# A change to a kernel

A Trainium2 kernel in raw Bass. Each change is traced through the code before it is run; then its result is given, and at the end why.

## The inputs

From the reference program:

~~~python
kernel_name = 'mk_perceiver_d2_seqx_r2_dd84e4'
~~~

The reference program's inputs, by name, type and shape:

~~~text
x: float32 [1, 512, 512]
ctx_1024: float32 [1, 8192, 512]
pos_BxS2: int32 [1, 8192]
mask_Bx1xSxS2_ik1: int32 [1, 1, 512, 8192]
L0_xattn_Wv: float32 [32, 32]
L0_xattn_Wk: float32 [32, 32]
L0_xattn_Wq: float32 [32, 32]
L0_xattn_Wo: float32 [512, 512]
L0_xattn_bo: float32 [512]
L0_attn_in_proj_w: float32 [512, 2048]
L0_attn_conv_w: float32 [1024, 4]
L0_attn_conv_b: float32 [1024]
L0_attn_x_proj_w: float32 [1024, 64]
L0_attn_dt_proj_w: float32 [32, 1024]
L0_attn_dt_proj_b: float32 [1024]
L0_attn_A_log: float32 [1024, 16]
L0_attn_D: float32 [1024]
L0_attn_out_proj_w: float32 [1024, 512]
L0_attn_ln_g: float32 [512]
L0_attn_ln_b: float32 [512]
L0_ffn_gate_w: float32 [8, 512]
L0_ffn_gate_bias: float32 [8]
L0_ffn_Wu: float32 [8, 2048, 512]
L0_ffn_bu: float32 [8, 2048]
L0_ffn_Wd: float32 [8, 512, 2048]
L0_ffn_bd: float32 [8, 512]
L0_ffn_sWu: float32 [2048, 512]
L0_ffn_sbu: float32 [2048]
L0_ffn_sWd: float32 [512, 2048]
L0_ffn_sbd: float32 [512]
L1_xattn_Wq: float32 [512, 512]
L1_xattn_Wk: float32 [512, 512]
L1_xattn_Wv: float32 [512, 512]
L1_xattn_Wo: float32 [512, 512]
L1_xattn_bo: float32 [512]
L1_attn_slope_rate: float32 [8, 1, 1]
L1_attn_qkvu_w: float32 [2048, 512]
L1_attn_qkvu_b: float32 [2048]
L1_attn_out_w: float32 [512, 512]
L1_attn_out_b: float32 [512]
L1_attn_theta: float32 [8, 1, 64]
L1_ffn_w_qkv: float32 [512, 1536]
L1_ffn_w_o: float32 [512, 512]
L1_ffn_g1: float32 [512]
L1_ffn_b1: float32 [512]
L1_ffn_wg: float32 [512, 8]
L1_ffn_w1: float32 [8, 512, 2048]
L1_ffn_bb1: float32 [8, 2048]
L1_ffn_w2: float32 [8, 2048, 512]
L1_ffn_bb2: float32 [8, 512]
L1_ffn_g2: float32 [512]
L1_ffn_b2: float32 [512]
~~~

## The kernel

This version passes the check below. Parts that the changes do not touch are left out, as marked.

~~~python
from contextlib import ExitStack
import concourse.bass as bass
from concourse import mybir
F32 = mybir.dt.float32
F32R = mybir.dt.float32r
BF16 = mybir.dt.bfloat16
F8 = mybir.dt.float8e4
I32 = mybir.dt.int32
ALU = mybir.AluOpType
ACT = mybir.ActivationFunctionType
AXIS_X = mybir.AxisListType.X
P = 128
T = 512
D = 512
S2 = 8192
TT = T // P
DT = D // P
H = 16
DH = D // H
E = 8
# ... lines 21 to 30 left out
NST = 16
DTR = 32
GT = DIN // P
NH = 4
LH = 8
LD = D // LH
FU = 4
NU = FF // (FU * P)
# ... lines 39 to 43 left out
        self.ctx = ctx
        self.live, self.old, self.cleared = [], [], []
        self.ntmp = 0
        self.ident = self.sbuf(ctx, "ident", [P, P], F32)
        self.ident_big = self.sbuf(ctx, "ident_big", [P, P], BF16)
        self.ones = self.sbuf(ctx, "ones", [P, P], F32)
        self.x = self.sbuf(ctx, "x", [P, TT, D], F32)
        self.xnT = self.sbuf(ctx, "xnT", [P, DT, T], F32)
        self.psum = ctx.enter_context(nc.psum_tensor("psum", [P, 8, 512], F32))
    def bank(self, n):
        return self.psum[:, n, :]
    def sbuf(self, ctx, name, shape, dt):
        self.ntmp += 1
        return ctx.enter_context(self.nc.sbuf_tensor(f"{name}_{self.ntmp}", shape, dt))
    def sem(self, name, keep=False):
        self.ntmp += 1
        s = self.nc.alloc_semaphore(name=f"{name}_{self.ntmp}")
        if not keep:
            self.live.append(s)
        return s
# ... lines 64 to 73 left out
def matmuls(e, out, terms, start=True, stop=True):
    ins = None
    for n, (lhsT, rhs) in enumerate(terms):
        ins = e.matmul(out, lhsT, rhs, start=start and n == 0, stop=stop and n == len(terms) - 1)
    return ins
# ... lines 79 to 81 left out
    s_x, s_zero = k.sem("s_x_loaded"), k.sem("s_ident_cleared")
    with k.nc.Block() as block:
        @block.sync
        def _(e):
            e.dma_start(k.x[:], k.i["x"].rearrange("o (i p) d -> p (o i) d", p=P)).then_inc(s_x, 16)
            e.wait_ge(s_x, 16)
            k.clear_old(e)
# ... lines 89 to 107 left out
        self.s_root = k.sem("s_ln_root")
        self.s_scaled = k.sem("s_ln_scaled")
        self.s_rec = k.sem("s_ln_rec")
        self.s_rows = k.sem("s_ln_rows")
# ... lines 112 to 121 left out
    def act_root(self, a):
        a.wait_ge(self.s_var, 1)
        a.activation(self.rstd[:], self.rstd[:], ACT.Sqrt).then_inc(self.s_root, 1)
# ... lines 125 to 151 left out
    def dve_turned(self, v, dst, gain=None):
# ... lines 153 to 175 left out
        norm = Norm(k, ctx)
# ... lines 177 to 182 left out
        s_out = [k.sem("s_k1v1_stored") for _ in range(2)]
        s_cxhi, s_cxlo, s_mask = k.sem("s_cx_hi"), k.sem("s_cx_lo"), k.sem("s_mask_k")
        s_kmm, s_khi, s_klo = k.sem("s_k_mm"), k.sem("s_k_hi"), k.sem("s_k_lo")
        s_vmm, s_vcp = k.sem("s_v_mm"), k.sem("s_v_copied")
# ... lines 187 to 271 left out
            def _(e):
                e.memset(m4[:], 0.0).then_inc(s_clear, 1)
# ... lines 274 to 354 left out
        self.part = [k.sbuf(ctx, f"q_{n}", [P, DT, T], F32R) for n in ("hi", "lo")]
        self.s_mm, self.s_hi, self.s_lo = k.sem("s_q_mm"), k.sem("s_q_hi"), k.sem("s_q_lo")
        self.s_out = k.sem("s_q_stored")
# ... lines 358 to 395 left out
    s_v = [k.sem("s_v") for _ in range(2)]
# ... lines 397 to 407 left out
    s_maskq, s_proj, s_xadd = k.sem("s_mask_q_done"), k.sem("s_proj"), k.sem("s_x_added")
# ... lines 409 to 575 left out
            def head_rows(h):
                g = slice(DH * (h % 4), DH * (h % 4) + DH)
                e.wait_ge(s_head, h + 1)
                e.activation(attT[g, h // 4, :], misc[0:DH, :], ACT.Copy).then_inc(s_att, 1)
                if h % 4 == 0 and h > 0:
                    e.wait_ge(s_rec, 2 * (h // 4))
                e.activation(den4[g, :], misc[DH:2 * DH, :], ACT.Copy).then_inc(s_att, 1)
# ... lines 583 to 736 left out
                    def _(e):
                        q.sp(e)
                        k.clear_old(e)
                    @block.tensor
                    def _(e):
                        q.pe(e, lambda c: [(m4[:], k.xnT[:, c, :])])
                    @block.scalar
                    def _(e):
                        q.act(e)
                    @block.vector
                    def _(e):
                        q.dve(e)
# ... lines 749 to 771 left out
                    def _(e):
                        e.dma_start(wq3[:], k.i["L1_xattn_WqT3"].rearrange("(k p) (h n) -> p k h n", p=P, n=QROWS)
                                    ).then_inc(s_wq3, 16)
                        e.dma_start(x_rows, k.x[:]).then_inc(s_kept, 16)
                        q.sp(e)
                        e.wait_ge(s_kept, 16)
                        k.clear_old(e)
# ... lines 779 to 788 left out
                    def _(e):
                        norm.act_root(e)
                        e.wait_ge(s_wq3, 16)
                        for c in range(DT):
                            e.activation(wq[:, c, :].rearrange("p (h n) -> p h n", n=DH), wq3[:, c, :, 0:DH], ACT.Copy
                                         ).then_inc(s_wq, 1)
                        q.act(e)
                    @block.tensor
                    def _(e):
                        norm.pe_turn(e, xn)
                        e.wait_ge(s_wq, DT)
                        e.wait_ge(norm.s_xT, DT)
                        q.pe(e, lambda c: [(wq[:, d, c * P:(c + 1) * P], k.xnT[:, d, :]) for d in range(DT)])
# ... lines 802 to 811 left out
        xn = k.sbuf(ctx, "xn", [P, TT, D], F32)
# ... lines 813 to 817 left out
        first, second = Norm(k, ctx), Norm(k, ctx)
        s_w = [k.sem("s_in_proj") for _ in range(DT)]
        s_c, s_pad = k.sem("s_cols"), k.sem("s_padded")
        s_whi, s_wlo, s_wlo3 = k.sem("s_w_hi"), k.sem("s_w_lo"), k.sem("s_w_lo_last")
        s_xhi, s_xlo = k.sem("s_x_hi"), k.sem("s_x_lo")
        s_proj, s_taken, s_conv, s_silu = k.sem("s_proj"), k.sem("s_u_taken"), k.sem("s_conv"), k.sem("s_silu")
# ... lines 824 to 836 left out
            def _(e):
                for c in range(DT - 1):
                    e.wait_ge(s_whi, c + 1)
                    e.tensor_tensor(w_part[1][:, c, :], w[:, c, :], w_part[0][:, c, :].bitcast(F32), ALU.subtract
                                    ).then_inc(s_wlo, 1)
                for b in range(3):
                    e.memset(up[b][:, 0:PAD], 0.0).then_inc(s_pad, 1)
# ... lines 844 to 925 left out
        s_w = k.sem("s_scanw")
# ... lines 927 to 931 left out
            def _(e):
                e.dma_start(xp[:], k.i["L0_attn_x_proj_w"].rearrange("(k p) n -> p k n", p=P)).then_inc(s_w, 16)
                e.dma_start(dtw[:], k.i["L0_attn_dt_proj_w"]).then_inc(s_w, 16)
                e.dma_start(dtb[:], k.i["L0_attn_dt_proj_bC"]).then_inc(s_w, 16)
                e.dma_start(dcol[:], k.i["L0_attn_DC"]).then_inc(s_w, 16)
                e.dma_start(a[:], k.i["L0_attn_A_log"].rearrange("(k p) n -> p k n", p=P)).then_inc(s_w, 16)
                k.clear_old(e)
# ... lines 939 to 999 left out
    last = GT * NST
# ... lines 1001 to 1004 left out
        s_h, s_c, s_sum, s_y, s_z = k.sem("s_states"), k.sem("s_c_states"), k.sem("s_y_sum"), k.sem("s_y"), k.sem("s_yz")
# ... lines 1006 to 1015 left out
            def _(e):
                e.dma_start(k.xnT[:], out_w[:, 0:DT, :]).then_inc(s_half, 16)
                k.clear_old(e)
            @block.scalar
            def _(e):
                for n in range(last):
                    if n >= n_da:
                        e.wait_ge(s_h, n - n_da + 1)
                    m, st = divmod(n, NST)
                    e.activation(da(n), delta[:, m, :], ACT.Exp, scale=a[:, m, st:st + 1]).then_inc(s_da, 1)
            @block.gpsimd
            def _(e):
                for step in range(GT * per):
                    m, g = divmod(step, per)
                    if step >= n_db:
                        e.wait_ge(s_sum, NH * (step - n_db + 1))
                    e.tensor_tensor(db[step % n_db][:], du[:, m, :].unsqueeze(1).to_broadcast([P, NH, T]),
                                    bc[0][:, g * NH:(g + 1) * NH, :], ALU.mult).then_inc(s_db, 1)
# ... lines 1034 to 1060 left out
            def _(e):
                for n in range(last):
                    m, st = divmod(n, NST)
                    if st == 0 and m >= 2:
                        e.wait_ge(s_y, m - 1)
                    e.wait_ge(s_c, n + 1)
                    e.matmul(y(m), k.ident[:], db_of(n), start=st == 0, stop=st == NST - 1).then_inc(s_sum, 1)
# ... lines 1068 to 1089 left out
                def _(e):
                    e.dma_start(w[:], out_w[:, DT:, :]).then_inc(s_w, 16)
                    k.clear_old(e)
                @block.tensor
                def _(e):
                    e.wait_ge(s_half, 16)
                    e.wait_ge(s_w, 16)
                    for i in range(TT):
                        rows = slice(i * P, (i + 1) * P)
                        matmuls(e, k.bank(i), [(zs[:, c, rows], k.xnT[:, c, :]) for c in range(DT)] +
                                [(zs[:, c, rows], w[:, c - DT, :]) for c in range(DT, GT)]).then_inc(s_mm, 1)
                @block.vector
                def _(e):
                    for i in range(TT):
                        e.wait_ge(s_mm, i + 1)
                        e.tensor_tensor(k.x[:, i, :], k.x[:, i, :], k.bank(i), ALU.add).then_inc(s_x, 1)
# ... lines 1106 to 1108 left out
GRP = 4
# ... lines 1110 to 1131 left out
        self.k, self.to, self.w_gate, self.bias_row, self.softmax = k, routes, w_gate, bias_row, softmax
        self.s = k.sbuf(tmp, "scores", [P, TT, E], F32)
        self.before = k.sbuf(tmp, "before", [P, E, E], F32)
# ... lines 1135 to 1146 left out
        self.first = k.sbuf(tmp, "spill_first", [P, E], F32)
        self.spread = k.sbuf(tmp, "spread", [P, E, E], F32)
        self.at = k.sbuf(tmp, "slot_of_expert", [P, TT, E], F32)
# ... lines 1150 to 1169 left out
        g.affine_select(out=self.before[:], in_=self.before[:], compare_op=ALU.is_gt, fill=0.0, base=0,
                        pattern=[[1, E], [-1, E]], channel_multiplier=0).then_inc(self.s_const, 1)
        g.affine_select(out=self.tri[:], in_=self.tri[:], compare_op=ALU.is_gt, fill=0.0, base=0,
                        pattern=[[1, P]], channel_multiplier=-1).then_inc(self.s_const, 1)
# ... lines 1174 to 1181 left out
        both = self.sel[2]
# ... lines 1183 to 1316 left out
        self.part = [k.sbuf(tmp, f"up_bias_{n}", [P, P], F32R) for n in ("hi", "lo")]
        self.down_part = [k.sbuf(tmp, f"down_bias_{n}", [E, D], F32R) for n in ("hi", "lo")]
        self.s_mm, self.s_hi, self.s_lo = k.sem("s_bias_mm"), k.sem("s_bias_hi"), k.sem("s_bias_lo")
        self.s_out = k.sem("s_bias_stored")
# ... lines 1321 to 1342 left out
        self.src, self.part = src, part
# ... lines 1344 to 1352 left out
def sparse_experts(k, ctx, rows, route, bias, up_w, down_w, func, acc, pick, spare):
# ... lines 1354 to 1379 left out
    with nc.Block() as block:
# ... lines 1381 to 1535 left out
        def _(e):
# ... lines 1537 to 1569 left out
            for s in range(UNITS + 1):
# ... lines 1571 to 1575 left out
                g, at = divmod(s, GRP * NU)
# ... lines 1577 to 1588 left out
class SharedExpert:
    def __init__(self, k, ctx, up_w, down_w, up_b, down_b, acc, func, scale):
        self.k, self.up_w, self.down_w, self.up_b, self.down_b = k, up_w, down_w, up_b, down_b
        self.acc, self.func, self.scale = acc, func, scale
        self.last = NU * FU
        self.x_part = [k.sbuf(ctx, f"x_{n}", [P, DT, T], F32R) for n in ("hi", "lo")]
        self.raw = [[k.sbuf(ctx, f"{n}_raw", [P, FU, D], F32) for n in ("up", "down")] for _ in range(2)]
        self.part = [[[k.sbuf(ctx, f"{n}_{h}", [P, FU, D], F32R) for h in ("hi", "lo")] for n in ("up", "down")]
                     for _ in range(2)]
# ... lines 1598 to 1657 left out
    def pe_down(self, e, s):
# ... lines 1659 to 1663 left out
        for i in range(TT):
# ... lines 1665 to 1667 left out
            ins = matmuls(e, self.k.bank(i), [(self.h_part[r][a][:, cols], self.part[b][1][c][:, j, :])
# ... lines 1669 to 1694 left out
def l0_experts(k):
    with ExitStack() as outer:
        xn = k.sbuf(outer, "xn", [P, TT, D], F32)
        x_part = [k.sbuf(outer, f"x_rows_{n}", [P, TT, D], F32R) for n in ("hi", "lo")]
        to = Routes(k, outer)
        with ExitStack() as ctx:
# ... lines 1701 to 1708 left out
            bias = BiasRows(k, ctx, cols, down_b)
            rows = Rows(k, xn, x_part)
            ex = SharedExpert(k, ctx, k.i["L0_ffn_sWu"], k.i["L0_ffn_sWd"], up_b, shared_b[:], k.x, ACT.Gelu, 0.1)
            s_w = k.sem("s_moe0")
            with k.nc.Block() as block:
                @block.sync
                def _(e):
                    e.dma_start(up_b[:], k.i["L0_ffn_sbuC"]).then_inc(s_w, 16)
                    e.dma_start(cols[:], k.i["L0_ffn_buC"]).then_inc(s_w, 16)
                    e.dma_start(down_b[:], k.i["L0_ffn_bd"]).then_inc(s_w, 16)
                    e.dma_start(shared_b[:], k.i["L0_ffn_sbd"].rearrange("(o n) -> o n", o=1)).then_inc(s_w, 16)
                    e.dma_start(gw[:], k.i["L0_ffn_gate_wT"].rearrange("(k p) n -> p k n", p=P)).then_inc(s_w, 16)
                    e.dma_start(gb[:], k.i["L0_ffn_gate_bias"].rearrange("(o n) -> o n", o=1)).then_inc(s_w, 16)
# ... lines 1722 to 1725 left out
                def _(e):
                    route.pool(e)
                @block.tensor
                def _(e):
# ... lines 1730 to 1737 left out
                    e.wait_ge(s_w, 96)
# ... lines 1739 to 1741 left out
                def _(e):
# ... lines 1743 to 1752 left out
                    e.wait_ge(s_w, 96)
                    ex.act(e, also)
                @block.vector
                def _(e):
# ... lines 1757 to 1766 left out
                    norm.dve_rows(e, xn, k.x)
                    norm.dve_turned(e, k.xnT)
                    ex.dve_first_split(e)
                    ex.dve_x(e)
                    ex.dve(e, also)
            k.block_over()
        with ExitStack() as ctx:
            pick = k.sbuf(ctx, "pick", [P, TT, GRP * P], F32R)
            sparse_experts(k, ctx, rows, to, bias, k.i["L0_ffn_Wu"], k.i["L0_ffn_Wd"], ACT.Gelu, k.x, pick[:],
                           k.xnT)
PI = 3.141592653589793
MAGIC = 12582912.0
C1 = 6.28125
C2 = 0.0019350051879882812
C3 = 2 * PI - C1 - C2
# ... lines 1782 to 2001 stand in the diff
def causal_projections(k, ctx, xn, v, stack, causal, loads):
    nc, i = k.nc, k.i
    with ExitStack() as tmp:
        w = k.sbuf(tmp, "w_qkv", [P, DT, 3 * D], F32)
        qT = k.sbuf(tmp, "qT", [P, DT, T], F32)
        kT = k.sbuf(tmp, "kT", [P, DT, T], F32)
        part = [k.sbuf(tmp, n, [P, DT, T], F32R) for n in ("part_hi", "part_lo")]
        norm = Norm(k, tmp)
        s_w, s_causal, s_stack = k.sem("s_ffnw"), k.sem("s_causal"), k.sem("s_stack")
        s_qkmm, s_qkcp, s_vmm, s_vcp = k.sem("s_qk_mm"), k.sem("s_qk_copied"), k.sem("s_v_mm"), k.sem("s_v_copied")
        s_hi, s_lo = k.sem("s_part_hi"), k.sem("s_part_lo")
        with nc.Block() as block:
            @block.sync
            def _(e):
                e.dma_start(w[:], i["L1_ffn_w_qkv"].rearrange("(k p) n -> p k n", p=P)).then_inc(s_w, 16)
                for dst, src, sem in loads:
                    e.dma_start(dst, src).then_inc(sem, 16)
                for n in range(2):
                    e.wait_ge(s_lo, n + 1)
                    for r, lo in enumerate(((0, 1, 0), (0, 0, 1))[n]):
                        for g in range(4):
                            e.dma_start(stack[n][r * DH:(r + 1) * DH, g, :, :].bitcast(F32),
                                        part[lo][g * DH:(g + 1) * DH, :, :].bitcast(F32)).then_inc(s_stack, 16)
# ... lines 2025 to 2027 left out
            def _(e):
                e.memset(causal[:], 0.0).then_inc(s_causal, 1)
                e.wait_ge(s_causal, 1)
                e.affine_select(out=causal[:], in_=causal[:], compare_op=ALU.is_ge, fill=NEG_BIG, base=(TT - 1) * P,
                                pattern=[[-1, (TT - 1) * P + T]], channel_multiplier=1)
            @block.tensor
            def _(e):
                norm.pe_turn(e, xn)
                e.wait_ge(norm.s_xT, DT)
                e.wait_ge(s_w, 16)
                for n in range(2 * DT):
# ... lines 2039 to 2041 left out
                    matmuls(e, k.bank(2 + n % 2), [(w[:, c, cols], k.xnT[:, c, :]) for c in range(DT)]
                            ).then_inc(s_qkmm, 1)
                for m in range(TT):
# ... lines 2045 to 2048 left out
                    matmuls(e, k.bank(2 + m % 2), [(k.xnT[:, c, m * P:(m + 1) * P], w[:, c, 2 * D:]) for c in range(DT)]
                            ).then_inc(s_vmm, 1)
            @block.scalar
            def _(e):
                norm.act_root(e)
                for n in range(2 * DT):
                    e.wait_ge(s_qkmm, n + 1)
                    e.activation((qT, kT)[n // DT][:, n % DT, :], k.bank(2 + n % 2), ACT.Copy).then_inc(s_qkcp, 1)
                for m in range(TT):
                    e.wait_ge(s_vmm, m + 1)
                    e.activation(v[:, m, :], k.bank(2 + m % 2), ACT.Copy).then_inc(s_vcp, 1)
# ... lines 2060 to 2072 left out
def causal_heads(k, ctx, v, stack, causal):
# ... lines 2074 to 2080 left out
    s_val, s_att = k.sem("s_values"), k.sem("s_att")
    scale = DH ** -0.5
# ... lines 2083 to 2086 left out
    with nc.Block() as block:
        @block.sync
        def _(e):
            k.clear_old(e)
        @block.tensor
        def _(e):
# ... lines 2093 to 2099 left out
            def turn(n):
# ... lines 2101 to 2104 left out
                for m in range(i + 1):
                    ins = e.transpose(k.bank(3 + n % 3)[:, m * P:(m + 1) * P], s_sb[n % NS][:, m * P:(m + 1) * P],
                                      k.ident[:])
                ins.then_inc(s_turn, 1)
            def values(n):
# ... lines 2110 to 2115 left out
                for m in range(i + 1):
                    for g in range(NG):
                        ins = e.matmul(out[g * DH:(g + 1) * DH, :], v[:, m, (h + g) * DH:(h + g + 1) * DH],
# ... lines 2119 to 2177 left out
def causal_to_routes(k, hh, gain2, x_part, to):
    nc, i = k.nc, k.i
    with ExitStack() as outer:
# ... lines 2181 to 2183 left out
        xn = k.sbuf(outer, "xn", [P, TT, D], F32)
# ... lines 2185 to 2199 left out
        with ExitStack() as ctx:
            norm = Norm(k, ctx)
            route = Router(k, ctx, to, gw, None, True)
            bias = BiasRows(k, ctx, cols, down_b)
            rows = Rows(k, hh, x_part)
            s_proj, s_o, s_xb = k.sem("s_o_mm"), k.sem("s_o_added"), k.sem("s_x_plus_b2")
            with nc.Block() as block:
                @block.sync
                def _(e):
                    bias.sp(e)
                    k.clear_old(e)
                @block.gpsimd
                def _(e):
                    route.pool(e)
# ... lines 2214 to 2226 left out
                def _(e):
                    e.wait_ge(s_small, 7 * 16)
                    bias.act(e)
                    norm.act_root(e)
                    e.wait_ge(norm.s_rows, TT)
                    rows.act(e)
                    route.act(e)
# ... lines 2234 to 2251 left out
def l1_ffn(k):
    nc, i = k.nc, k.i
    with ExitStack() as outer:
# ... lines 2255 to 2257 left out
        to = Routes(k, outer)
        rows, bias = causal_to_routes(k, hh, gain2, x_part, to)
# ... lines 2260 to 2263 left out
        last = Norm(k, outer)
        s_out = [k.sem("s_out") for _ in range(TT)]
        with nc.Block() as block:
            @block.vector
            def _(e):
                last.dve_variance(e, hh)
                last.dve_rows_gained(e, k.x, hh, gain2[:], lambda m: k.x[:, m, :])
            @block.scalar
            def _(e):
                last.act_root(e)
            @block.sync
            def _(e):
                rows = k.out.rearrange("o (i p) d -> p (o i) d", p=P)
                for m in range(TT):
                    e.wait_ge(last.s_rows, m + 1)
                    e.dma_start(rows[:, m, :], k.x[:, m, :]).then_inc(s_out[m], 16)
                for m in range(TT):
                    e.wait_ge(s_out[m], 16)
# ... lines 2282 to 2290 left out
def _laid_out(inputs):
    import numpy as np
    a = {k: np.asarray(v) for k, v in inputs.items()}
    def columns(v):
        return v.reshape(-1, P).T
# ... lines 2296 to 2302 left out
    ctx = a["ctx_1024"][0]
    mask = a["mask_Bx1xSxS2_ik1"][0, 0]
    d = {"x": a["x"], "ctxT": ctx.T, "mask": mask, "maskT": mask.T,
         "ctx_heads": ctx.reshape(KT, P, H, DH).transpose(2, 1, 0, 3).reshape(H, P, KT * DH)}
    for k in ("L0_xattn_Wq", "L0_xattn_Wk", "L0_xattn_bo", "L0_attn_in_proj_w", "L0_attn_conv_w",
              "L0_attn_x_proj_w", "L0_attn_dt_proj_w", "L0_attn_A_log", "L0_attn_out_proj_w", "L0_ffn_bd",
              "L0_ffn_sbd", "L0_ffn_gate_bias", "L1_xattn_bo", "L1_attn_slope_rate", "L1_attn_out_b",
# ... lines 2310 to 2315 left out
    for k in ("L0_attn_ln_g", "L0_attn_ln_b", "L0_attn_conv_b", "L0_attn_dt_proj_b", "L0_attn_D"):
        d[k + "C"] = columns(a[k])
    d["L0_ffn_buC"] = columns(a["L0_ffn_bu"].reshape(-1))
    d["L0_ffn_sbuC"] = columns(a["L0_ffn_sbu"])
    d["L1_ffn_bb1C"] = columns(a["L1_ffn_bb1"].reshape(-1))
    d["L1_xattn_WqT3"] = np.tile(a["L1_xattn_Wq"].T.reshape(D, H, 1, DH), (1, 1, 3, 1)).reshape(D, H * QROWS)
    d["L0_ffn_Wu"] = up(a["L0_ffn_Wu"].transpose(0, 2, 1))
    d["L0_ffn_sWu"] = up(a["L0_ffn_sWu"].T[None])[0]
    d["L0_ffn_Wd"] = down(a["L0_ffn_Wd"].transpose(0, 2, 1))
    d["L0_ffn_sWd"] = down(a["L0_ffn_sWd"].T[None])[0]
    d["L1_ffn_w1"] = up(a["L1_ffn_w1"])
# ... lines 2327 to 2338 stand in the diff
    import concourse.bacc as bacc
    from concourse.bass_utils import run_bass_kernel_spmd
    nc = bacc.Bacc("TRN2", target_bir_lowering=False, num_devices=1)
    arrays, aps = {}, {}
    for name, value in _laid_out(inputs).items():
        value = np.ascontiguousarray(value)
        arrays["in_" + name] = value
        aps[name] = nc.dram_tensor("in_" + name, value.shape, mybir.dt.from_np(value.dtype),
                                   kind="ExternalInput").ap()
    out = nc.dram_tensor("out_x", (1, T, D), F32, kind="ExternalOutput").ap()
# ... lines 2349 to 2351 left out
~~~

## The check

Each version is built for the chip and then run in the instruction-level simulator with its race detector on. The run must end, and the outputs must be finite and agree with the reference within bounds. A version can fail by a data race, a semaphore race, a deadlock, NaN or inf, wrong values, a read of memory that it has not written, or a refusal by the build. The simulator fills memory that was never written with NaN and refuses most reads of bytes that still belong to an earlier tile.

## Change 1, to the kernel above

~~~diff
--- before.py
+++ after.py
@@ -1782,220 +1782,305 @@
 def l1_linear(k):
     nc, i = k.nc, k.i
     with ExitStack() as ctx:
-        w = {n: k.sbuf(ctx, f"w_{n}", [P, DT, c], F32)
-             for n, c in (("q", LH * P), ("k", LH * P), ("v", D), ("u", D), ("o", D))}
-        tab = k.sbuf(ctx, "cos_sin", [P, LH, T], F32)
-        qk = [k.sbuf(ctx, "qk_cat", [P, T], F32) for _ in range(4)]
-        theta = k.sbuf(ctx, "theta", [P, LH], F32)
-        shift = k.sbuf(ctx, "shift", [P, 1], F32)
-        bqk = k.sbuf(ctx, "b_qk", [P, 2, LH], F32)
+        w = {n: k.sbuf(ctx, f"w_{n}", [P, DT, D], F32) for n in "qkuvo"}
+        tab = k.sbuf(ctx, "cos_sin", [P, 2, DT, T], F32)
+        turns = k.sbuf(ctx, "turns", [P, DT, T], F32)
+        q, kk = [k.sbuf(ctx, f"{n}_cos_sin", [P, 2, DT, T], F32) for n in "qk"]
+        theta, slope_c = [k.sbuf(ctx, n, [P, DT], F32) for n in ("theta", "slope_column")]
+        bqk = k.sbuf(ctx, "b_qk", [P, 2, DT], F32)
         bu = k.sbuf(ctx, "b_u", [P, DT], F32)
-        bv = k.sbuf(ctx, "b_v", [1, D], F32)
-        bo = k.sbuf(ctx, "b_o", [1, D], F32)
+        bv, bo = [k.sbuf(ctx, n, [P, D], F32) for n in ("b_v", "b_o")]
         slope = k.sbuf(ctx, "slope", [P, LH], F32)
         v = k.sbuf(ctx, "v", [P, TT, D], F32)
         uT = k.sbuf(ctx, "uT", [P, DT, T], F32)
-        oT = k.sbuf(ctx, "oT", [P, DT, T], F32)
-        tril = k.sbuf(ctx, "tril", [P, TT, T], F32)
+        tril = k.sbuf(ctx, "tril", [P, P], F32)
         idx = k.sbuf(ctx, "idx", [P, T], F32)
-        turns = k.sbuf(ctx, "turns", [P, T], F32)
-        frac = k.sbuf(ctx, "turn_shift", [P, 1], F32)
-        e_sb = [k.sbuf(ctx, "energy", [P, T], F32) for _ in range(3)]
-        mh = [k.sbuf(ctx, "decay", [P, TT, T], F32) for _ in range(2)]
-        xn = k.sbuf(ctx, "xn", [P, TT, D], F32)
+        decay = k.sbuf(ctx, "decay", [P, LH, P], F32)
+        block = k.sbuf(ctx, "head_blocks", [P, P], F32)
+        kt = [k.sbuf(ctx, "k_rows", [P, 2, TT, P], F32) for _ in range(2)]
+        e_sb = [k.sbuf(ctx, "energy", [P, 2, T], F32) for _ in range(2)]
+        kv = k.sbuf(ctx, "kv", [P, 2, TT, P], F32)
+        part = k.sbuf(ctx, "kv_sums", [P, 3, 2, P], F32)
+        state = [k.sbuf(ctx, "state", [P, 2, TT, P], F32) for _ in range(2)]
+        rs = k.sbuf(ctx, "rs", [P, TT], F32)
+        xn = k.sbuf(ctx, "xn_then_gated", [P, TT, D], F32)
+        gated, sq = xn, turns
         norm = Norm(k, ctx)
         s_c = k.sem("s_linc")
-        s_w = {n: k.sem("s_linw_" + n) for n in "uvqko"}
-        s_tril, s_idx, s_shift = k.sem("s_tril"), k.sem("s_idx"), k.sem("s_shift")
+        s_w = {n: k.sem("s_linw_" + n) for n in w}
+        s_tril, s_idx, s_block, s_xb = k.sem("s_tril"), k.sem("s_idx"), k.sem("s_head_blocks"), k.sem("s_x_plus_b")
         s_umm, s_u, s_vmm, s_v = k.sem("s_u_mm"), k.sem("s_u"), k.sem("s_v_mm"), k.sem("s_v")
-        s_ang, s_tab = k.sem("s_angle"), k.sem("s_tab")
-        s_qkmm, s_qksilu, s_qk = k.sem("s_qk_mm"), k.sem("s_qk_silu"), k.sem("s_qk")
-        s_decay, s_emm, s_e, s_val, s_o = (k.sem("s_decay"), k.sem("s_energy_mm"), k.sem("s_energy"),
-                                           k.sem("s_value_mm"), k.sem("s_oT"))
-        s_sq, s_sqmm, s_rs, s_root, s_ou = (k.sem("s_sq"), k.sem("s_sq_mm"), k.sem("s_rs"), k.sem("s_rs_root"),
-                                            k.sem("s_ou"))
-        s_out, s_x = k.sem("s_out_mm"), k.sem("s_x_added")
-        sq, rs = e_sb[0], e_sb[1]
-        def head_rows(h):
-            return slice(LD * (h % 2), LD * (h % 2) + LD)
-        with nc.Block() as block:
-            @block.sync
-            def _(e):
-                e.dma_start(theta[:], i["L1_attn_theta2"]).then_inc(s_c, 16)
-                e.dma_start(bqk[:, 0, :], i["L1_attn_b_q2"]).then_inc(s_c, 16)
-                e.dma_start(bqk[:, 1, :], i["L1_attn_b_k2"]).then_inc(s_c, 16)
+        s_base, s_ang, s_tab, s_decay = k.sem("s_base_angle"), k.sem("s_angle"), k.sem("s_tab"), k.sem("s_decay")
+        s_qkmm, s_silu, s_qk = k.sem("s_qk_mm"), k.sem("s_qk_silu"), k.sem("s_qk")
+        s_tmm, s_kt, s_kvmm, s_kv, s_state = (k.sem("s_k_turned"), k.sem("s_k_rows"), k.sem("s_kv_mm"), k.sem("s_kv"),
+                                              k.sem("s_state"))
+        s_emm, s_e = [k.sem("s_energy_mm") for _ in range(2)], k.sem("s_energy")
+        s_omm, s_o, s_sq, s_ss, s_rs, s_root = (k.sem("s_out_mm"), k.sem("s_gated"), k.sem("s_sq"), k.sem("s_sq_sum"),
+                                                k.sem("s_rs"), k.sem("s_rs_root"))
+        s_proj, s_x = k.sem("s_proj"), k.sem("s_x_added")
+        n_c = 8 * 16
+        def chunk(n):
+            return slice(n * P, (n + 1) * P)
+        def head(ab):
+            return slice(ab * LD, (ab + 1) * LD)
+        def by_chunk(ap):
+            return ap.rearrange("p (j n) -> p j n", n=P)
+        with nc.Block() as blk:
+            @blk.sync
+            def _(e):
+                e.dma_start(theta[:], i["L1_attn_thetaC"]).then_inc(s_c, 16)
+                e.dma_start(bqk[:, 0, :], i["L1_attn_b_qC"]).then_inc(s_c, 16)
+                e.dma_start(bqk[:, 1, :], i["L1_attn_b_kC"]).then_inc(s_c, 16)
                 e.dma_start(bu[:], i["L1_attn_b_uC"]).then_inc(s_c, 16)
-                e.dma_start(bv[:], i["L1_attn_b_v"]).then_inc(s_c, 16)
-                e.dma_start(bo[:], i["L1_attn_out_b"].rearrange("(o n) -> o n", o=1)).then_inc(s_c, 16)
+                e.dma_start(slope_c[:], i["L1_attn_slopeC"]).then_inc(s_c, 16)
                 e.dma_start(slope[:], i["L1_attn_slope_rate"].rearrange("h a b -> (h a b)").partition_broadcast(P)
                             ).then_inc(s_c, 16)
-                for n, key in (("u", "w_uT"), ("v", "w_vT"), ("q", "w_qT2"), ("k", "w_kT2"), ("o", "out_wT")):
+                e.dma_start(bv[:], i["L1_attn_b_v"].partition_broadcast(P)).then_inc(s_c, 16)
+                e.dma_start(bo[:], i["L1_attn_out_b"].partition_broadcast(P)).then_inc(s_c, 16)
+                for n, key in (("q", "w_qT"), ("k", "w_kT"), ("u", "w_uT"), ("v", "w_vT"), ("o", "out_wT")):
                     e.dma_start(w[n][:], i["L1_attn_" + key].rearrange("(k p) n -> p k n", p=P)).then_inc(s_w[n], 16)
                 k.clear_old(e)
-            @block.gpsimd
-            def _(e):
+            @blk.gpsimd
+            def _(e):
+                e.iota(idx[:], [[1, T]], base=0, channel_multiplier=0, allow_small_or_imprecise_dtypes=True
+                       ).then_inc(s_idx, 1)
                 e.memset(tril[:], 1.0).then_inc(s_tril, 1)
                 e.wait_ge(s_tril, 1)
+                e.affine_select(out=tril[:], in_=tril[:], compare_op=ALU.is_ge, fill=0.0, base=0, pattern=[[1, P]],
+                                channel_multiplier=-1).then_inc(s_tril, 1)
+                e.memset(block[:], 0.0).then_inc(s_block, 1)
+                for ab in range(2):
+                    e.wait_ge(s_block, ab + 1)
+                    e.memset(block[head(ab), head(ab)], 1.0).then_inc(s_block, 1)
+                e.wait_ge(norm.s_rows, TT)
+                e.wait_ge(s_c, n_c)
+                e.wait_ge(s_block, 3)
                 for m in range(TT):
-                    e.affine_select(out=tril[:, m, :], in_=tril[:, m, :], compare_op=ALU.is_ge, fill=0.0, base=-m * P,
-                                    pattern=[[1, T]], channel_multiplier=-1).then_inc(s_tril, 1)
-                e.iota(idx[:], [[1, T]], base=0, channel_multiplier=0, allow_small_or_imprecise_dtypes=True
-                       ).then_inc(s_idx, 1)
-                e.wait_ge(s_idx, 1)
-                e.memset(shift[0:LD, :], PI / 2).then_inc(s_shift, 1)
-                e.wait_ge(s_shift, 1)
-                e.memset(shift[LD:, :], 0.0).then_inc(s_shift, 1)
-            @block.tensor
-            def _(e):
-                def project(h):
-                    for n, name in enumerate("qk"):
-                        if h > 0:
-                            e.wait_ge(s_qksilu, 2 * (h - 1) + n + 1)
+                    if m > 0:
+                        e.wait_ge(s_xb, m)
+                    e.tensor_tensor(k.x[:, m, :], k.x[:, m, :], bo[:], ALU.add).then_inc(s_xb, 1)
+            @blk.tensor
+            def _(e):
+                def turn_keys(c):
+                    for n in range(2):
+                        if n == 0:
+                            e.wait_ge(s_qk, 4 * c + 2)
+                        if c > 0:
+                            e.wait_ge(s_kt, 2 * (c - 1) + n + 1)
                         else:
                             e.wait_ge(s_v, TT - 1 + n)
-                        matmuls(e, k.bank(n), [(w[name][:, c, h * P:(h + 1) * P], k.xnT[:, c, :]) for c in range(DT)]
-                                ).then_inc(s_qkmm, 1)
-                def value(h, m):
-                    n = TT * h + m
-                    e.wait_ge(s_e, n + 1)
-                    if h >= 4 and h % 2 == 0 and m == 0:
-                        e.wait_ge(s_o, h - 2)
-                    e.matmul(k.bank(6 + (h // 2) % 2)[head_rows(h), :], v[:, m, h * LD:(h + 1) * LD], e_sb[n % 3][:],
-                             start=m == 0, stop=m == TT - 1, skip_group_check=True).then_inc(s_val, 1)
+                        for j in range(TT):
+                            ins = e.transpose(k.bank(n)[:, chunk(j)], kk[:, n, c, chunk(j)], k.ident[:])
+                        ins.then_inc(s_tmm, 1)
+                def energy(c):
+                    e.wait_ge(s_qk, 4 * c + 4)
+                    if c > 0:
+                        e.wait_ge(s_e, 2 * c)
+                    for j in range(TT):
+                        for n in range(2):
+                            for ab in range(2):
+                                ins = e.matmul(k.bank(2 + ab)[:, chunk(j)], kk[head(ab), n, c, chunk(j)],
+                                               q[head(ab), n, c, chunk(j)], start=n == 0, stop=n == 1)
+                                if j == TT - 1 and n == 1:
+                                    ins.then_inc(s_emm[ab], 1)
+                def keys_values(c):
+                    e.wait_ge(s_kt, 2 * c + 2)
+                    for n in range(2):
+                        if c > 0:
+                            e.wait_ge(s_kv, 2 * (c - 1) + n + 1)
+                        for j in range(TT):
+                            ins = e.matmul(k.bank(4 + n)[:, chunk(j)], kt[c % 2][:, n, j, :], v[:, j, chunk(c)],
+                                           start=True, stop=True)
+                        ins.then_inc(s_kvmm, 1)
+                def output(c):
+                    e.wait_ge(s_state, 7 * (c + 1))
+                    e.wait_ge(s_e, 2 * c + 2)
+                    if c >= 2:
+                        e.wait_ge(s_o, c - 1)
+                        e.wait_ge(s_sq, c - 1)
+                    out = k.bank(6 + c % 2)
+                    for j in range(TT):
+                        for n in range(2):
+                            e.matmul(out[:, chunk(j)], state[c % 2][:, n, j, :], q[:, n, c, chunk(j)], start=n == 0,
+                                     stop=False, skip_group_check=True)
+                        for ab in range(2):
+                            ins = e.matmul(out[head(ab), chunk(j)], v[:, j, c * P + ab * LD:c * P + ab * LD + LD],
+                                           e_sb[c % 2][:, ab, chunk(j)], start=False, stop=True, skip_group_check=True)
+                    ins.then_inc(s_omm, 1)
                 norm.pe_turn(e, xn)
                 e.wait_ge(norm.s_xT, DT)
+                for c in range(DT):
+                    for n, name in enumerate("qk"):
+                        e.wait_ge(s_w[name], 16)
+                        if c > 0:
+                            e.wait_ge(s_silu, 2 * (c - 1) + n + 1)
+                        matmuls(e, k.bank(n), [(w[name][:, d, chunk(c)], k.xnT[:, d, :]) for d in range(DT)]
+                                ).then_inc(s_qkmm, 1)
                 e.wait_ge(s_w["u"], 16)
                 for m in range(DT):
-                    if m >= 2:
+                    if m < 2:
+                        e.wait_ge(s_silu, 2 * DT - 1 + m)
+                    else:
                         e.wait_ge(s_u, m - 1)
-                    matmuls(e, k.bank(m % 2), [(w["u"][:, c, m * P:(m + 1) * P], k.xnT[:, c, :]) for c in range(DT)]
+                    matmuls(e, k.bank(m % 2), [(w["u"][:, d, chunk(m)], k.xnT[:, d, :]) for d in range(DT)]
                             ).then_inc(s_umm, 1)
                 e.wait_ge(s_w["v"], 16)
-                e.wait_ge(s_c, 112)
                 for m in range(TT):
                     if m < 2:
                         e.wait_ge(s_u, DT - 1 + m)
                     else:
                         e.wait_ge(s_v, m - 1)
-                    matmuls(e, k.bank(m % 2), [(k.xnT[:, c, m * P:(m + 1) * P], w["v"][:, c, :]) for c in range(DT)] +
-                            [(k.ones[0:1, :], bv[:])]).then_inc(s_vmm, 1)
-                e.wait_ge(s_w["q"], 16)
-                e.wait_ge(s_w["k"], 16)
-                project(0)
+                    matmuls(e, k.bank(m % 2), [(k.xnT[:, d, chunk(m)], w["v"][:, d, :]) for d in range(DT)]
+                            ).then_inc(s_vmm, 1)
+                energy(0)
+                turn_keys(0)
+                for c in range(DT):
+                    if c + 1 < DT:
+                        turn_keys(c + 1)
+                    keys_values(c)
+                    if c + 1 < DT:
+                        energy(c + 1)
+                    output(c)
+                e.wait_ge(s_sq, DT)
+                for m in range(TT):
+                    ins = matmuls(e, k.bank(2)[:, m:m + 1], [(sq[:, c, chunk(m)], k.ones[:, 0:1]) for c in range(DT)])
+                ins.then_inc(s_ss, 1)
+                e.wait_ge(s_w["o"], 16)
+                e.wait_ge(s_o, DT)
+                for m in range(TT):
+                    matmuls(e, k.bank((0, 1, 4, 5)[m]), [(gated[:, c, chunk(m)], w["o"][:, c, :]) for c in range(DT)]
+                            ).then_inc(s_proj, 1)
+            @blk.scalar
+            def _(e):
+                norm.act_root(e)
+                e.wait_ge(s_c, n_c)
+                e.activation(slope_c[:], slope_c[:], ACT.Exp).then_inc(s_decay, 1)
+                e.wait_ge(s_tril, 2)
                 for h in range(LH):
-                    if h + 1 < LH:
-                        project(h + 1)
-                    e.wait_ge(s_qk, 2 * h + 2)
-                    for m in range(TT):
-                        if h > 0:
-                            e.wait_ge(s_e, TT * (h - 1) + m + 1)
-                        e.matmul(k.bank(2 + m), qk[2 * (h % 2) + 1][:, m * P:(m + 1) * P], qk[2 * (h % 2)][:],
-                                 start=True, stop=True).then_inc(s_emm, 1)
-                        if m > 0:
-                            value(h, m - 1)
-                    value(h, TT - 1)
-                for m in range(DT):
-                    e.wait_ge(s_sq, m + 1)
-                    e.matmul(k.bank(0), k.ones[:], sq[:], start=m == 0, stop=m == DT - 1).then_inc(s_sqmm, 1)
-                e.wait_ge(s_w["o"], 16)
-                e.wait_ge(s_ou, 2 * DT)
-                for m in range(TT):
-                    matmuls(e, k.bank(2 + m), [(oT[:, c, m * P:(m + 1) * P], w["o"][:, c, :]) for c in range(DT)] +
-                            [(k.ones[0:1, :], bo[:])]).then_inc(s_out, 1)
-            @block.scalar
-            def _(e):
-                def project(h):
-                    for n in range(2):
-                        e.wait_ge(s_qkmm, 2 * h + n + 1)
-                        if h >= 2:
-                            e.wait_ge(s_emm, TT * (h - 1))
-                        e.activation(qk[2 * (h % 2) + n][:], k.bank(n), ACT.Silu, bias=bqk[:, n, h:h + 1]
-                                     ).then_inc(s_qksilu, 1)
-                    if h == 0:
-                        e.wait_ge(s_tril, TT + 1)
-                    if h >= 2:
-                        e.wait_ge(s_e, TT * (h - 1))
-                    e.activation(mh[h % 2][:], tril[:], ACT.Exp, scale=slope[:, h:h + 1]).then_inc(s_decay, 1)
-                norm.act_root(e)
-                e.wait_ge(s_c, 112)
+                    e.activation(decay[:, h, :], tril[:], ACT.Exp, scale=slope[:, h:h + 1]).then_inc(s_decay, 1)
+                for c in range(DT):
+                    for n, dst in enumerate((q, kk)):
+                        e.wait_ge(s_qkmm, 2 * c + n + 1)
+                        e.activation(dst[:, 0, c, :], k.bank(n), ACT.Silu, bias=bqk[:, n, c:c + 1]).then_inc(s_silu, 1)
+                for n in range(2):
+                    e.wait_ge(s_ang, 8 * (n + 1))
+                    e.activation(tab[:, n, :, :], tab[:, n, :, :], ACT.Sin).then_inc(s_tab, 1)
                 for m in range(DT):
                     e.wait_ge(s_umm, m + 1)
                     e.activation(uT[:, m, :], k.bank(m % 2), ACT.Identity, bias=bu[:, m:m + 1]).then_inc(s_u, 1)
-                for m in range(TT):
-                    e.wait_ge(s_vmm, m + 1)
-                    e.activation(v[:, m, :], k.bank(m % 2), ACT.Copy).then_inc(s_v, 1)
-                for h in range(LH):
-                    e.wait_ge(s_ang, 9 * (h + 1))
-                    e.activation(tab[:, h, :], tab[:, h, :], ACT.Sin).then_inc(s_tab, 1)
-                for h in range(LH):
-                    project(h)
+                def key_rows(c):
+                    for n in range(2):
+                        e.wait_ge(s_tmm, 2 * c + n + 1)
+                        if c >= 2:
+                            e.wait_ge(s_kvmm, 2 * (c - 1))
+                        e.activation(kt[c % 2][:, n, :, :], by_chunk(k.bank(n)), ACT.Copy).then_inc(s_kt, 1)
+                key_rows(0)
+                for c in range(DT):
+                    if c + 1 < DT:
+                        key_rows(c + 1)
+                    e.wait_ge(s_o, c + 1)
+                    e.activation(sq[:, c, :], k.bank(6 + c % 2), ACT.Square).then_inc(s_sq, 1)
                 e.wait_ge(s_rs, 1)
                 e.activation(rs[:], rs[:], ACT.Sqrt).then_inc(s_root, 1)
-            @block.vector
-            def _(e):
-                def project(h):
+            @blk.vector
+            def _(e):
+                def tables():
+                    base = tab[:, 1, :, :]
+                    for c in range(DT):
+                        e.tensor_scalar(tab[:, 1, c, :], idx[:], theta[:, c:c + 1], None, ALU.mult).then_inc(s_base, 1)
+                    e.wait_ge(s_base, DT)
+                    for n, shift in enumerate((PI / 2, 0.0)):
+                        ang = tab[:, n, :, :]
+                        at = 8 * n
+                        if n > 0:
+                            e.wait_ge(s_ang, at)
+                        e.tensor_scalar(turns[:], base, 1 / (2 * PI), shift / (2 * PI), ALU.mult, ALU.add
+                                        ).then_inc(s_ang, 1)
+                        e.wait_ge(s_ang, at + 1)
+                        e.tensor_scalar(turns[:], turns[:], MAGIC, None, ALU.add).then_inc(s_ang, 1)
+                        e.wait_ge(s_ang, at + 2)
+                        e.tensor_scalar(turns[:], turns[:], MAGIC, None, ALU.subtract).then_inc(s_ang, 1)
+                        for m, c in enumerate((C1, C2, C3)):
+                            e.wait_ge(s_ang, at + 3 + m)
+                            e.scalar_tensor_tensor(out=ang, in0=turns[:], scalar=-c, in1=base if m == 0 else ang,
+                                                   op0=ALU.mult, op1=ALU.add).then_inc(s_ang, 1)
+                        e.wait_ge(s_ang, at + 6)
+                        e.tensor_scalar(ang, ang, shift, PI, ALU.add, ALU.min).then_inc(s_ang, 1)
+                        e.wait_ge(s_ang, at + 7)
+                        e.tensor_scalar(ang, ang, -PI, None, ALU.max).then_inc(s_ang, 1)
+                def turned(c):
+                    for m, buf in enumerate((kk, q)):
+                        e.wait_ge(s_silu, 2 * c + 2 - m)
+                        e.tensor_tensor(buf[:, 1, c, :], buf[:, 0, c, :], tab[:, 1, c, :], ALU.mult).then_inc(s_qk, 1)
+                        e.wait_ge(s_qk, 4 * c + 2 * m + 1)
+                        e.tensor_tensor(buf[:, 0, c, :], buf[:, 0, c, :], tab[:, 0, c, :], ALU.mult).then_inc(s_qk, 1)
+                def weigh(c):
+                    for ab in range(2):
+                        e.wait_ge(s_emm[ab], c + 1)
+                        if c >= 2 and ab == 0:
+                            e.wait_ge(s_omm, c - 1)
+                        e.tensor_tensor(by_chunk(e_sb[c % 2][:, ab, :]), by_chunk(k.bank(2 + ab)),
+                                        decay[:, 2 * c + ab, :].unsqueeze(1).to_broadcast([P, TT, P]), ALU.mult
+                                        ).then_inc(s_e, 1)
+                def states(c):
                     for n in range(2):
-                        buf = qk[2 * (h % 2) + n]
-                        e.wait_ge(s_qksilu, 2 * h + n + 1)
-                        e.tensor_tensor(buf[:], buf[:], tab[:, h, :], ALU.mult).then_inc(s_qk, 1)
+                        e.wait_ge(s_kvmm, 2 * c + n + 1)
+                        if c > 0:
+                            e.wait_ge(s_state, 7 * c)
+                        e.tensor_tensor(kv[:, n, :, :], by_chunk(k.bank(4 + n)),
+                                        block[:].unsqueeze(1).to_broadcast([P, TT, P]), ALU.mult).then_inc(s_kv, 1)
+                    ex = slope_c[:, c:c + 1]
+                    first, last, three = (part[:, n, :, :] for n in range(3))
+                    kv0, kv1, kv2, kv3 = (kv[:, :, j, :] for j in range(TT))
+                    to = [state[c % 2][:, :, j, :] for j in range(TT)]
+                    e.wait_ge(s_kv, 2 * c + 2)
+                    if c >= 2:
+                        e.wait_ge(s_omm, c - 1)
+                    e.tensor_tensor(first, kv0, kv1, ALU.add).then_inc(s_state, 1)
+                    e.tensor_tensor(last, kv2, kv3, ALU.add).then_inc(s_state, 1)
+                    e.wait_ge(s_state, 7 * c + 2)
+                    e.tensor_tensor(three, first, kv2, ALU.add).then_inc(s_state, 1)
+                    e.tensor_tensor(to[0], last, kv1, ALU.add).then_inc(s_state, 1)
+                    e.scalar_tensor_tensor(out=to[1], in0=kv0, scalar=ex, in1=last, op0=ALU.mult, op1=ALU.add
+                                           ).then_inc(s_state, 1)
+                    e.scalar_tensor_tensor(out=to[2], in0=first, scalar=ex, in1=kv3, op0=ALU.mult, op1=ALU.add
+                                           ).then_inc(s_state, 1)
+                    e.wait_ge(s_state, 7 * c + 3)
+                    e.tensor_scalar(to[3], three, ex, None, ALU.mult).then_inc(s_state, 1)
                 norm.dve_variance(e, k.x)
                 norm.dve_rows(e, xn, k.x)
                 norm.dve_turned(e, k.xnT)
-                e.wait_ge(s_shift, 2)
-                e.tensor_scalar(frac[:], shift[:], 1 / (2 * PI), None, ALU.mult).then_inc(s_shift, 1)
-                e.wait_ge(s_shift, 3)
                 e.wait_ge(s_idx, 1)
-                e.wait_ge(s_c, 112)
-                for h in range(LH):
-                    ang = tab[:, h, :]
-                    at = 9 * h
-                    e.tensor_scalar(ang, idx[:], theta[:, h:h + 1], None, ALU.mult).then_inc(s_ang, 1)
-                    e.wait_ge(s_ang, at + 1)
-                    e.tensor_scalar(turns[:], ang, 1 / (2 * PI), frac[:], ALU.mult, ALU.add).then_inc(s_ang, 1)
-                    e.wait_ge(s_ang, at + 2)
-                    e.tensor_scalar(turns[:], turns[:], MAGIC, None, ALU.add).then_inc(s_ang, 1)
-                    e.wait_ge(s_ang, at + 3)
-                    e.tensor_scalar(turns[:], turns[:], MAGIC, None, ALU.subtract).then_inc(s_ang, 1)
-                    for n, c in enumerate((C1, C2, C3)):
-                        e.wait_ge(s_ang, at + 4 + n)
-                        e.scalar_tensor_tensor(out=ang, in0=turns[:], scalar=-c, in1=ang, op0=ALU.mult, op1=ALU.add
-                                               ).then_inc(s_ang, 1)
-                    e.wait_ge(s_ang, at + 7)
-                    e.tensor_scalar(ang, ang, shift[:], PI, ALU.add, ALU.min).then_inc(s_ang, 1)
-                    e.wait_ge(s_ang, at + 8)
-                    e.tensor_scalar(ang, ang, -PI, None, ALU.max).then_inc(s_ang, 1)
-                e.wait_ge(s_tab, LH)
-                e.wait_ge(s_u, DT)
-                project(0)
-                for h in range(LH):
-                    if h + 1 < LH:
-                        project(h + 1)
-                    e.wait_ge(s_decay, h + 1)
-                    for m in range(TT):
-                        n = TT * h + m
-                        e.wait_ge(s_emm, n + 1)
-                        if n >= 3:
-                            e.wait_ge(s_val, n - 2)
-                        e.tensor_tensor(e_sb[n % 3][:], k.bank(2 + m), mh[h % 2][:, m, :], ALU.mult).then_inc(s_e, 1)
-                    e.wait_ge(s_val, TT * (h + 1))
-                    e.tensor_copy(oT[head_rows(h), h // 2, :], k.bank(6 + (h // 2) % 2)[head_rows(h), :]).then_inc(s_o, 1)
-                e.wait_ge(s_o, LH)
-                for m in range(DT):
-                    if m > 0:
-                        e.wait_ge(s_sqmm, m)
-                    e.tensor_tensor(sq[:], oT[:, m, :], oT[:, m, :], ALU.mult).then_inc(s_sq, 1)
-                e.wait_ge(s_sqmm, DT)
-                e.tensor_scalar(rs[:], k.bank(0), 1.0 / D, 1e-6, ALU.mult, ALU.add).then_inc(s_rs, 1)
+                e.wait_ge(s_c, n_c)
+                tables()
+                e.wait_ge(s_tab, 2)
+                turned(0)
+                turned(1)
+                for m in range(TT):
+                    e.wait_ge(s_vmm, m + 1)
+                    e.tensor_tensor(v[:, m, :], k.bank(m % 2), bv[:], ALU.add).then_inc(s_v, 1)
+                e.wait_ge(s_decay, 1 + LH)
+                e.wait_ge(s_block, 3)
+                weigh(0)
+                for c in range(DT):
+                    if c + 2 < DT:
+                        turned(c + 2)
+                    states(c)
+                    if c + 1 < DT:
+                        weigh(c + 1)
+                    e.wait_ge(s_omm, c + 1)
+                    e.wait_ge(s_u, DT)
+                    e.tensor_tensor(gated[:, c, :], k.bank(6 + c % 2), uT[:, c, :], ALU.mult).then_inc(s_o, 1)
+                e.wait_ge(s_ss, 1)
+                e.tensor_scalar(rs[:], k.bank(2)[:, 0:TT], 1.0 / D, 1e-6, ALU.mult, ALU.add).then_inc(s_rs, 1)
                 e.wait_ge(s_root, 1)
                 e.reciprocal(rs[:], rs[:]).then_inc(s_rs, 1)
                 e.wait_ge(s_rs, 2)
-                for m in range(DT):
-                    e.tensor_tensor(oT[:, m, :], oT[:, m, :], rs[:], ALU.mult).then_inc(s_ou, 1)
-                    e.wait_ge(s_ou, 2 * m + 1)
-                    e.tensor_tensor(oT[:, m, :], oT[:, m, :], uT[:, m, :], ALU.mult).then_inc(s_ou, 1)
                 for m in range(TT):
-                    e.wait_ge(s_out, m + 1)
-                    e.tensor_tensor(k.x[:, m, :], k.x[:, m, :], k.bank(2 + m), ALU.add).then_inc(s_x, 1)
+                    e.wait_ge(s_proj, m + 1)
+                    e.wait_ge(s_xb, TT)
+                    e.scalar_tensor_tensor(out=k.x[:, m, :], in0=k.bank((0, 1, 4, 5)[m]), scalar=rs[:, m:m + 1],
+                                           in1=k.x[:, m, :], op0=ALU.mult, op1=ALU.add).then_inc(s_x, 1)
         k.block_over()
 NG = 4
 NS, NB = 5, NG + 3
@@ -2327,12 +2412,13 @@
     d["L1_ffn_w2"] = down(a["L1_ffn_w2"])
     w = a["L1_attn_qkvu_w"].reshape(4, D, D)
     b = a["L1_attn_qkvu_b"].reshape(4, D)
-    for n, k in ((0, "q"), (1, "k")):
-        d[f"L1_attn_w_{k}T2"] = np.tile(w[n].T.reshape(D, LH, 1, LD), (1, 1, 2, 1)).reshape(D, LH * P)
-        d[f"L1_attn_b_{k}2"] = np.tile(b[n].reshape(LH, LD), (1, 2)).T
-    d["L1_attn_w_vT"], d["L1_attn_w_uT"] = w[2].T, w[3].T
-    d["L1_attn_b_v"], d["L1_attn_b_uC"] = b[2:3], columns(b[3])
-    d["L1_attn_theta2"] = np.tile(a["L1_attn_theta"].reshape(LH, LD), (1, 2)).T
+    for n, k in enumerate("qkvu"):
+        d[f"L1_attn_w_{k}T"] = w[n].T
+    for n, k in ((0, "q"), (1, "k"), (3, "u")):
+        d[f"L1_attn_b_{k}C"] = columns(b[n])
+    d["L1_attn_b_v"] = b[2]
+    d["L1_attn_thetaC"] = columns(a["L1_attn_theta"].reshape(-1))
+    d["L1_attn_slopeC"] = columns(np.repeat(a["L1_attn_slope_rate"].reshape(-1), LD))
     return d
 def kernel(**inputs):
     import numpy as np
~~~

### Trace

1. Hunks in order.
   - `l1_linear` buffers: `w` narrows to five `[P, DT, D]`. `tab`, `turns`, `q`, `kk`, `decay`, `block`, `kt`, `e_sb`, `kv`, `part` and `state` are new or reshaped. `gated` aliases `xn`, and `sq` aliases `turns`.
   - Semaphores: renamed and regrouped. `s_c` now counts eight DMAs.
   - sync: eight small loads and five weights. gpsimd: `idx`, `tril`, the block mask, and `k.x += bo`.
   - tensor: q/k, u, v projections on banks 0/1; key transposes on 0/1; energies on 2/3; key-value products on 4/5; outputs on 6/7; square sums on 2; projection on 0, 1, 4, 5.
   - scalar and vector: matching bodies.
   - `_laid_out`: new keys for q, k, theta and slope.

2. Space. Per partition in KiB: `w` 40, `tab` 16, `turns` 8, `q`+`kk` 32, `bv`+`bo` 4, `v` 8, `uT` 8, `tril` 0.5, `idx` 2, `decay` 4, `block` 0.5, `kt` 8, `e_sb` 8, `kv` 4, `part` 3, `state` 8, `xn` 8: about 162. The visible permanent buffers add 17.25. Norm's buffers are left out, but about 179 of the roughly 208 usable leaves wide room.

3. Inputs. `i["L1_attn_" + key]` reads `w_qT`, `w_kT`, `w_uT`, `w_vT`; the loop over `"qkvu"` writes those, with index 3 as u, as before. `out_wT` is untouched here. `thetaC`, `b_qC`, `b_kC`, `b_uC` come through `columns`, giving `[128, 4]`. `slopeC` repeats eight slopes 64 times: 512 values, so column c, row p holds head 2c + p//64. `b[2]` is 1-D, which suits `partition_broadcast`. The eight loads on `s_c` make 128 = `n_c`, waited in full.

4. Angles. Is `base` destroyed too early? Pass n=0 writes `tab[:, 0]` from `tab[:, 1]`; eight increments follow in the order scale, +MAGIC, -MAGIC, C1, C2, C3, min, max. Waits `at + 1` to `at + 7` match each producer. Pass n=1 begins after `s_ang` 8, and its C1 step overwrites `base` in place as its last use. ACT's Sin waits 8, then 16; DVE reads `tab` after `s_tab` 2. The values stay within ±PI by the clamps.

5. Does the algebra match the old mask? The old weight is `exp(slope * tril)`: exp(slope) where query >= key, and 1 elsewhere, not 0. New states: `to[0]` = kv1+kv2+kv3; `to[1]` = ex·kv0+kv2+kv3; `to[2]` = ex·(kv0+kv1)+kv3; `to[3]` = ex·(kv0+kv1+kv2). Earlier chunks carry ex, later ones 1, as required. The diagonal chunk has key on the partition, and `affine_select` keeps free - partition >= 0, the right orientation. Rows of `kv` are key dims, so the per-row `slope_c` column is right once `block` zeroes cross-head quarters.

6. Rotation. `turned(c)` writes `buf[:, 1]` from `buf[:, 0]`, waits `4 * c + 2 * m + 1`, then multiplies `buf[:, 0]` in place. For c=2, eight increments precede, so the wait is 9: correct. PE needs `4c+2` for keys and `4c+4` for both. Old code applied Silu before the table; this does as well.

7. Banks 0/1 reuse. q/k for c>0 wait `s_silu` 2(c-1)+n+1. u waits 7, 8, the final Silu reads, for m<2. v waits `s_u` 3, 4, the reads of u tiles 2 and 3. `turn_keys(0)` waits `s_v` 3, 4, the reads of v tiles 2 and 3. Later `turn_keys(c)` wait for `s_kt`. The final projection on 0 and 1 follows `keys_values(3)`, which waited `s_kt` 8. Each handover closes.

8. Energies use 64-row operands at partitions 0 and 64, which are different row tiles. The Trainium skill's PSUM page says different row tiles may not write one bank at once. Here `k.bank(2 + ab)` gives each its own bank. Within a bank each j finishes n=0, n=1 before the next start, and a start clears bits, not data. Reuse waits `s_e` 2c. `s_emm[ab]` rises once per c, at j=3, n=1.

9. Output groups. For each j the full-height pair starts with n=0, then the two 64-column pieces accumulate with start=False. All are sequential in one bank; the bits set by the first matmul cover both halves, so both add. The next j's start clears bits only after this j is complete. The two pieces share the same 128 rows, and different column tiles may share a bank by the same page family. The bank is read by DVE after `s_omm`, then by ACT after `s_o`, so the two readers do not collide. `output(c)`, c>=2, waits for both `s_o` and `s_sq` at c-1: at c=3 that is 2, the reads of c=1 on bank 7.

10. Double buffers. `kt` at c=2 waits `s_kvmm` 2, the end of `keys_values(0)`. `e_sb` and `state` at c=2 wait `s_omm` 1. `kv` is rewritten after `s_state` 7c, which also protects `part`. Inside `states`, `three` waits 7c+2 and `to[3]` waits 7c+3; the third increment is `three`. PE waits 7(c+1), so all four states are in place.

11. Deadlock by hand. c=0: PE runs `energy(0)`, `turn_keys(0)`, then `turn_keys(1)`, needing `s_kt` 1, 2 from `key_rows(0)`; `s_qk` 6 came from `turned(1)` before the v adds. `keys_values(0)` follows; `energy(1)` needs `s_e` 2 from `weigh(0)`, issued before DVE's loop. DVE: `turned(2)`, `states(0)`, `weigh(1)`, then waits `s_omm` 1, which `output(0)` gives after `energy(1)`. Middle trip c=1: ACT reaches `key_rows(2)` after `s_o` 1 and `sq` 0, needing `s_kvmm` 2, already met. c=2: `key_rows(3)` needs `s_tmm` 7, 8 from `turn_keys(3)`, whose `s_kt` 5, 6 came from `key_rows(2)` a trip earlier. Last trip c=3: no look-ahead remains; `output(3)` needs `s_state` 28 and `s_e` 8. The chain advances.

12. Aliases. Does `gated` overwrite `xn` while PE turns it? DVE writes after `s_omm` 1, and matmuls complete in program order after `pe_turn`. Does `sq` overwrite `turns` in use? ACT passed `s_ang` 16 earlier. Both close.

13. `k.x += bo` on gpsimd waits `norm.s_rows` TT. Norm's body is left out, but other blocks use the same count per row for completed rows. Operands are all SBUF, so legal. The final DVE add waits `s_xb` TT.

14. Tail. `k.bank(2)[:, m:m+1]` sums squares over 512 dims per token; bank 2 was freed by `s_e` 8. `rs` passes scale, Sqrt, reciprocal with waits between. Scaling after the projection is valid because `rs` is per token, and `bo` was added separately. Banks 4/5 were read before `s_state` 28. One PSUM tensor input per DVE instruction holds throughout.

15. Mask writes: `s_block` goes 1, 2, 3 with waits between; DVE waits 3. `s_tril` 2 gates `decay`; DVE waits `s_decay` 9, covering `slope_c`. `idx` is gated by `s_idx`. These close.

16. Weighing. No printed line leaves a fault. The riskiest new access is the mixed full-height and half-height accumulation in banks 6/7, closed by the per-j sequence with `start=n == 0` first and the `s_o`/`s_sq` waits. Residual doubt is the unseen Norm body and builder checks on the one-column matmul. The forecast is a pass.

Verdict before the run: it passes the check (chance of passing: 85 in 100).

### Result

The version passed the check.

## Why change 1 passed

A near version failed with a data race:

~~~text
PsumBankConflict: PSUM bank conflict (core 0): DVE READ(psum) and the earlier Activation READ(psum) both use PSUM bank 6, partitions 0-31, and nothing orders them: the earlier instruction is Activation instruction #1856 and engine DVE is only synchronized with Activation instructions through #1853.
Prior Instruction I-37253 : ACT Activation wait:S[s_out_mm_602]>=1 out=[dt.float32@turns_536_set:[[2048, 128], [1, 512]]] in=[dt.float32@psum_set+3072:[[4096, 128], [1, 512]], 0, 1, 0] func=ActivationFunctionType.Square  update:S[s_sq_604]++1
[cut]
~~~

From that version to this one:

~~~diff
--- before.py
+++ after.py
@@ -1979,5 +1979,5 @@
                     if c + 1 < DT:
                         key_rows(c + 1)
-                    e.wait_ge(s_omm, c + 1)
+                    e.wait_ge(s_o, c + 1)
                     e.activation(sq[:, c, :], k.bank(6 + c % 2), ACT.Square).then_inc(s_sq, 1)
                 e.wait_ge(s_rs, 1)
~~~

The tightest spot is the pair of readers on banks 6 and 7. After `output(c)` finishes, DVE reads `k.bank(6 + c % 2)` to form `gated`, and ACT reads the same bank for `Square`. The Trainium skill's PSUM page counts two reads from different engines in one bank and quadrant as a collision, so both waiting for the matmul is not enough; one must wait for the other.

In this version ACT executes `e.wait_ge(s_o, c + 1)`. `s_o` is incremented by the DVE multiply that reads the bank, so Square starts only when that read has completed. PE's later rewrite waits for both: `e.wait_ge(s_o, c - 1)` and `e.wait_ge(s_sq, c - 1)`.

The near version had `e.wait_ge(s_omm, c + 1)` there. The message shows the Square waiting on `S[s_out_mm_602]>=1`, which is c = 0 and bank 6, and a DVE read of bank 6 that nothing orders after it. The DVE instruction's own line is cut, but DVE's only printed read of bank 6 at that c in this function is the `gated` multiply, and its next one, at c = 2, follows `output(2)`, which waits for `s_sq` 1, so the pair is these two. The printed handovers of banks 0 to 5 within this function close on `s_silu`, `s_u`, `s_v`, `s_kt`, `s_e`, `s_kv` and `s_state`.

The trace in hindsight. The forecast was right. Step 9 decided it: "The bank is read by DVE after `s_omm`, then by ACT after `s_o`, so the two readers do not collide" states exactly the order that the near version lacked. Step 16 named the accumulation in banks 6/7 as the riskiest access and cited the `s_o`/`s_sq` waits, which guard PE's reuse; the reader pair got only that sentence.

Steps 2 and 13 rested on Norm's left-out body, and step 16 left builder treatment of the one-column matmul open; the pass settles these for the simulator. A chip run of this version is not run.

To carry over. When a change lets both ScalarE and VectorE read one PSUM bank and quadrant, check that one reader waits, directly or through another engine's waits, for the other's read to complete; a shared wait on the producing matmul leaves a read-read bank collision.
